# Decoder layer with self-attention, cross-attention and a quantised gated feed-forward

A Trainium2 kernel in raw Bass, and a series of changes to it. Each change is traced through the code, then its result is given.

The kernel runs a decoder layer on five engine programs: causal self-attention over 16 heads and 4 batches, cross-attention over 8 heads, then a feed-forward block on quantised activations and sign weights. Most matmul operands are kept as a high and a low float32r half, and `SPLIT` names the three half-by-half products that are accumulated in PSUM. The tensor engine fills the eight banks, the scalar engine copies out high halves, and the vector and GpSimd engines subtract to get low halves; the residual stays in `acc`. Most large buffers are placed by byte offset in one slab through `plan.at`, so tensors of different phases share bytes. Explicit semaphores such as `scores_full`, `logits_ready` and `k_lo` count items and tiles and order the engines.

## The inputs

The reference program's inputs, by name, type and shape:

~~~text
x: float32 [4, 512, 512]
ctx_2048: float32 [4, 512, 512]
L0_attn_W_K: float32 [16, 128, 512]
L0_attn_W_Q: float32 [16, 128, 512]
L0_attn_W_V: float32 [16, 128, 512]
L0_attn_W_O: float32 [512, 2048]
L0_xattn_gamma: float32 []
L0_ffn_W_g: float32 [2048, 512]
L0_ffn_W_u: float32 [2048, 512]
L0_ffn_W_d: float32 [512, 2048]
~~~

## The kernel

This version passes the check below. Parts that the changes do not touch are left out, as marked.

~~~python
import math
from contextlib import ExitStack
from dataclasses import dataclass
import numpy as np
import concourse.bass as bass
from concourse import mybir
F32 = mybir.dt.float32
F32R = mybir.dt.float32r
BF16 = mybir.dt.bfloat16
ALU = mybir.AluOpType
ACT = mybir.ActivationFunctionType
AX = mybir.AxisListType
P = 128
B, S, D = 4, 512, 512
H, DH = 16, 128
XH, XD = 8, 64
HID = 2048
NT = S // P
NC = D // P
NHT = HID // P
SPLIT = ((0, 0), (0, 1), (1, 0))
SCALE = 1.0 / math.sqrt(DH)
XSCALE = 1.0 / math.sqrt(XD)
MASKED = -1.0e10
LN_EPS = 1e-5
FFN_EPS = 1e-8
ROUND = 1.5 * 2.0 ** 23
def chunk_of(x, c):
    return x.rearrange("p (n c) -> p c n", c=NC)[:, c, :]
class Norm:
    def __init__(self, ctx, nc, name):
        sb = lambda n, shape: ctx.enter_context(nc.sbuf_tensor(f"{name}_{n}", shape, F32))
# ... lines 33 to 36 left out
        sem = lambda n: ctx.enter_context(nc.semaphore(f"{name}_{n}"))
# ... lines 38 to 42 left out
def wait_apart(eng, k, sem, value):
    if not isinstance(value, int):
        if eng.engine not in k.wait_value:
            k.wait_value[eng.engine] = eng.alloc_register("wait_value")
        eng.reg_mov(k.wait_value[eng.engine], value)
        value = k.wait_value[eng.engine]
    eng.wait_ge(k.ready, 1)
    eng.wait_ge(sem, value)
# ... lines 51 to 54 left out
class Plan:
    K = 1024
    def __init__(self, ctx, nc, kib):
        self.nc = nc
        self.slab = ctx.enter_context(nc.sbuf_tensor("plan", [P, kib * self.K // 4], F32))
        self.base = nc.sbuf_base - kib * self.K
    def at(self, name, kib, shape, dt=F32):
        return self.nc.alloc_sbuf_tensor_at(name, shape, dt, offset=self.base + kib * self.K)
# ... lines 63 to 69 left out
class ContextRows:
    def __init__(self, ctx, nc, context, gamma):
        sb = lambda n, shape: ctx.enter_context(nc.sbuf_tensor(n, shape, F32))
        sem = lambda n: ctx.enter_context(nc.semaphore(n))
        self.context, self.gamma_in = context, gamma
        self.tiles = context.rearrange("b (t p) d -> p (b t) d", p=P)
        self.kept = nc.dram_tensor("context_halves", (B, S, 2, D), F32).ap()
# ... lines 77 to 86 left out
    def load_tile(self, sp, b, t):
        sp.dma_start(self.nat[t][:], self.tiles[:, bass.ds(b * NT + t, 1), :].rearrange("p o d -> p (o d)")).then_inc(self.nat_loaded[t], 16)
    def load_split_tile(self, sp, n):
        sp.dma_start(self.pair[:, 1, :], self.tiles[:, bass.ds(n, 1), :].rearrange("p o d -> p (o d)")).then_inc(self.split_loaded, 16)
# ... lines 91 to 100 left out
    def keep_halves(self, sp, halves, k, n):
        wait_apart(sp, k, self.split_done, n + 2)
        sp.dma_start(self.kept_tiles[:, bass.ds(n, 1), :, :].rearrange("p o k d -> p (o k) d"), halves[:].bitcast(F32)).then_inc(self.halves_kept, 16)
# ... lines 104 to 107 left out
    def load_gamma(self, sp):
        sp.dma_start(self.gamma[:], self.gamma_in[None, :].to_broadcast([P, 1])).then_inc(self.gamma_loaded, 16)
class Signs:
    def __init__(self, ctx, nc):
        sem = lambda n: ctx.enter_context(nc.semaphore(n))
        self.gu = [nc.dram_tensor(f"sign_{n}_kept", (P, NC, HID), BF16).ap() for n in ("g", "u")]
        self.d = nc.dram_tensor("sign_d_kept", (P, NHT * D), F32).ap()
        self.kept, self.loaded = sem("signs_kept"), sem("signs_loaded")
    def make_room(self, plan):
        self.gT, self.uT = [plan.at(f"w{n}T", 76 + 16 * i, [P, NC, HID], BF16) for i, n in enumerate("gu")]
    def load_part(self, sp, n):
        c, half = n // 2, slice(n % 2 * HID // 2, (n % 2 + 1) * HID // 2)
        for out, x in ((self.gT, self.gu[0]), (self.uT, self.gu[1])):
            sp.dma_start(out[:, c, half], x[:, c, half]).then_inc(self.loaded, 16)
def norm_stats(nc, dve, k, norm, tiles, eps, n, first=False):
    if not first:
        wait_apart(dve, k, norm.done, n)
# ... lines 125 to 128 left out
def norm_var(nc, dve, k, norm, eps, n):
# ... lines 130 to 133 left out
    dve.wait_ge(norm.aggr_done, n + 1)
    nc.vector.tensor_scalar(norm.var[:], norm.mv[:, :, 1], eps, None, ALU.add).then_inc(norm.var_ready, 1)
def norm_apply(nc, dve, norm, tiles, outs, n, each=False):
    dve.wait_ge(norm.rstd_ready, n + 1)
    for t, x in enumerate(tiles):
# ... lines 139 to 154 left out
def norm_tiles(acc, b):
    return [acc[:, b * NT + t, :] for t in range(NT)]
def norm_gpsimd(nc, pool, norm, minus_half, n):
    pool.wait_ge(norm.var_ready, n + 1)
    nc.gpsimd.tensor_tensor(norm.rstd[:], norm.var[:], minus_half[:], ALU.pow).then_inc(norm.rstd_ready, 1)
def attention(nc, ctx, plan, banks, x_in, wk, wq, wv, wo, wg, wu, wd, acc, signs, rows, k, norm, cross):
    x_v = x_in.rearrange("b (t p) d -> p (b t) d", p=P)
    E, R = 4, 32
    AHEAD = 3
    ITEMS = H * B
    BEGIN = ["x0", "x1", "x2", "x3", "k0", "x4", "x5", "q0", "x6", "x7", "v0", "s0",
             "k1", "x8", "x9", "q1", "x10", "x11", "v1", "s1",
             "k2", "x12", "x13", "q2", "x14", "x15", "v2", "s2"]
    s_at = [sum(P * (u + 1) for u in range(t)) for t in range(NT)]
    NPAIR = P * NT * (NT + 1) // 2
    NPROB = NT * (NT + 1) // 2
    PCOLS, VCOLS = NPROB * R, NT * R
    SLAB = PCOLS + VCOLS
    p_at = [sum(NT - u for u in range(j)) for j in range(NT)]
    TURNS = ((0, 0, 1), (1, 0, 2), (2, 0, 2), (2, 2, 1), (3, 0, 2), (3, 2, 2))
    sb = lambda n, shape, dt=F32: ctx.enter_context(nc.sbuf_tensor(n, shape, dt))
    sem = lambda n: ctx.enter_context(nc.semaphore(n))
    halves_of = lambda n, kib, step, shape: [plan.at(f"{n}_{p}", kib + step * i, shape, F32R) for i, p in enumerate(("hi", "lo"))]
    raw = dict(zip(("wk", "wq", "wv", "wo"), rows.nat))
    xT = halves_of("xT", 0, 32, [P, NC, B * S])
    wT = {n: halves_of(f"{n}T", kib, 2, [P, D]) for n, kib in (("wk", 64), ("wq", 68), ("wv", 72), ("wo", 84))}
    w_turned = {n: plan.at(f"{n}_turned", 76 + 2 * i, [P, D]) for i, n in enumerate(raw)}
    kT = halves_of("kT", 88, 2, [P, S])
    qT = halves_of("qT", 92, 2, [P, S])
    zT = [halves_of("zT", 96, 2, [P, S]), halves_of("zT_last", 88, 2, [P, S])]
    probs = plan.at("probs", 100, [P, NPAIR])
    turned = plan.at("turned", 105, [P, E, SLAB])
    placed = [plan.at("placed", 112, [P, E, SLAB]), plan.at("placed_last", 76, [P, E, SLAB])]
    f_turned = plan.at("f_turned", 119, [P, D])
    sign_gu = [plan.at(f"sign_{n}", 121 + i, [P, NC, P], BF16) for i, n in enumerate("gu")]
    sign_d = plan.at("sign_d", 123, [P, D])
    halves = plan.at("ctx_halves", 125, [P, 2, D], F32R)
    pT = [halves_of(f"pT{i}", 129 + 10 * i, 5, [P, E, PCOLS]) for i in range(2)]
    v = [halves_of(f"v{i}", 149 + 4 * i, 2, [P, NT, E, R]) for i in range(2)]
    raw_ffn = rows.pair
    low = sb("neg_max", [P, B, NT])
    total = sb("prob_sum", [P, B, NT])
    recip = sb("prob_recip", [P, B, NT])
    scratch = [nc.dram_tensor(f"turned_scratch{i}", (P, E, SLAB), F32).ap() for i in range(2)]
    k_bank, q_bank, v_bank, z_bank = banks[0:4]
    s_bank = banks[4:8]
    FIRST = ITEMS - B
    Z_BANK = (z_bank, k_bank, z_bank, k_bank)
    X_BANK = {t: s_bank[t] if t < NT else (z_bank, s_bank[0], z_bank, s_bank[1])[t % NT] for t in range(B * NT)}
    x_loaded = [sem(f"x_loaded{t}") for t in range(B * NT)]
    w_loaded = {n: sem(f"{n}_loaded") for n in raw}
    w_turn = {n: sem(f"{n}_turn_done") for n in raw}
    w_hi = {n: sem(f"{n}_hi") for n in raw}
    w_lo = {n: sem(f"{n}_lo") for n in raw}
    f_loaded = {n: sem(f"{n}_loaded") for n in ("wg", "wu", "wd")}
    f_turn, signed, signs_kept = sem("ffn_turned"), sem("ffn_signed"), signs.kept
    xt_full, xt_hi, xt_lo = sem("xt_full"), sem("xt_hi"), sem("xt_lo")
    k_full, k_hi, k_lo = sem("k_full"), sem("k_hi"), sem("k_lo")
    q_full, q_hi, q_lo = sem("q_full"), sem("q_hi"), sem("q_lo")
    v_full, v_turn = sem("v_full"), sem("v_turned")
    scores_full, logits_ready, exp_done = sem("scores_full"), sem("logits_ready"), sem("exp_done")
    p_turn, written, landed = sem("probs_turned"), sem("turned_written"), sem("turned_landed")
    recip_ready = sem("recip_ready")
    pv_hi, p_lo, v_lo = sem("probs_values_hi"), sem("probs_lo"), sem("values_lo")
    z_full, z_hi, z_lo = sem("z_full"), sem("z_hi"), sem("z_lo")
    o_full, o_added = sem("o_full"), sem("o_added")
    def landed_probs(i):
        return placed[i][:, :, 0:PCOLS]
    def landed_values(i):
        return placed[i][:, :, PCOLS:SLAB].rearrange("p a (j s) -> p j a s", j=NT)
    def load_projection(eng, name, w, h):
        w_h = w[bass.ds(h, 1), :, :].rearrange("o (a s) (e j) -> e s (o a) j", s=R, e=E)
        for e in range(E):
            eng.dma_start(raw[name][e * R:(e + 1) * R, :].rearrange("s (a j) -> s a j", a=E),
                          w_h[e]).then_inc(w_loaded[name], 16)
    def load_output(eng, h):
        for e in range(E):
            eng.dma_start(raw["wo"][e * R:(e + 1) * R, :].rearrange("s (g r) -> s g r", r=R),
                          wo[:, bass.ds(h * DH + e * R, R)].rearrange("(g s) r -> s g r", s=R)).then_inc(w_loaded["wo"], 16)
    def load_gate_up(eng, name, h):
        w, slot = {"wg": (wg, 0), "wu": (wu, 1)}[name]
        w_h = w[bass.ds(h * P, P), :].rearrange("(a s) (e j) -> e s a j", s=R, e=E)
        for e in range(E):
            eng.dma_start(raw_ffn[e * R:(e + 1) * R, slot, :].rearrange("s (a j) -> s a j", a=E),
                          w_h[e]).then_inc(f_loaded[name], 16)
    def load_down(eng, h):
        for e in range(E):
            eng.dma_start(raw_ffn[e * R:(e + 1) * R, 0, :].rearrange("s (g r) -> s g r", r=R),
                          wd[:, bass.ds(h * P + e * R, R)].rearrange("(g s) r -> s g r", s=R)).then_inc(f_loaded["wd"], 16)
    def sync(sp):
        def exchange(i, par, loads=None, landing=0):
            sp.wait_ge(p_turn, i + 1)
            sp.dma_start(scratch[par], turned[:]).then_inc(written, 16)
# ... lines 248 to 250 left out
            if landing:
                sp.wait_ge(w_lo["wo"], H)
            elif not isinstance(i, int):
                sp.wait_ge(p_lo, i)
            elif i > 0:
                sp.wait_ge(p_lo, min(i, FIRST + 2))
            for c in range(E):
                sp.dma_start(placed[landing][c * R:(c + 1) * R, :, :],
                             scratch[par][:, c, :].rearrange("(a r) x -> r a x", a=E)).then_inc(landed, 16)
        def load_x(t):
            sp.dma_start(acc[:, t, :], x_v[:, t, :]).then_inc(x_loaded[t], 16)
# ... lines 262 to 338 left out
    def by_chunk(x):
        return x.rearrange("p (a c s) -> p c a s", a=E, c=NC)
# ... lines 341 to 346 left out
    def gpsimd(pool):
        def weight_lo(name, n):
            pool.wait_ge(w_hi[name], n)
            tmp, out = weight_views(name, 1)
            hi = weight_views(name, 0)[1]
            nc.gpsimd.tensor_tensor(out, tmp, hi.bitcast(F32), ALU.subtract).then_inc(w_lo[name], 1)
        def halves_lo(i, par, landing=0):
            pool.wait_ge(pv_hi, i * 2 + 1)
# ... lines 355 to 371 left out
                rows.split(nc, pool, halves, k, h)
        with pool.Fori(0, H - 1) as h:
            for b in range(B):
                step(h, b)
        weight_lo("wo", H)
        halves_lo(FIRST + 1, 1)
        pool.wait_ge(v_full, ITEMS)
        cross.clear_values(pool)
        halves_lo(FIRST + 2, 0, 1)
        norm_gpsimd(nc, pool, norm, k.minus_half, 0)
        halves_lo(FIRST + 3, 1)
        rows.split(nc, pool, halves, k, H - 1)
        pool.wait_ge(rows.split_done, H + 1)
        cross.begin_gpsimd(pool)
    def tensor(pe):
        def project(name, b, bank, full):
            w = wT[name]
            n = 0
            for wp, xp in SPLIT:
                for c in range(NC):
                    n += 1
                    last = nc.tensor.matmul(bank[:], w[wp][:, c * P:(c + 1) * P], xT[xp][:, c, b * S:(b + 1) * S],
                                            start=(n == 1), stop=(n == 3 * NC))
            last.then_inc(full, 1)
        def scores():
            for t in range(NT):
                for n, (qp, kp) in enumerate(SPLIT):
                    last = nc.tensor.matmul(s_bank[t][:, 0:(t + 1) * P], qT[qp][:, t * P:(t + 1) * P],
                                            kT[kp][:, 0:(t + 1) * P], start=(n == 0), stop=(n == 2))
                last.then_inc(scores_full, 1)
        def values_product(i, b, bank):
            if not isinstance(i, int):
                pe.wait_ge(z_lo, i + 1)
            elif i > FIRST + 1:
                pe.wait_ge(z_lo, i)
            else:
                pe.wait_ge(z_lo, FIRST + 1)
            pe.wait_ge(v_lo, i + 1)
            pe.wait_ge(p_lo, i + 1)
            n = 0
            for j in range(NT):
                for vp, pp in SPLIT:
                    n += 1
                    last_mm = nc.tensor.matmul(bank[:, j * P:S].rearrange("p (t a s) -> p t a s", a=E, s=R),
                                               v[b % 2][vp][:, j].rearrange("p a s -> p (a s)"),
                                               pT[b % 2][pp][:].rearrange("p a (n s) -> p n a s", s=R)[:, p_at[j]:p_at[j] + NT - j],
                                               start=(n == 1), stop=(n == 3 * NT))
            last_mm.then_inc(z_full, 1)
        def output_product(i, second=0):
            pe.wait_ge(z_lo, i + 2)
            for t in range(NT):
                if isinstance(i, int) and i > FIRST:
                    pe.wait_ge(o_added, (i - 1) * NT + (t + 1))
                for n, (zp, wp) in enumerate(SPLIT):
                    last_mm = nc.tensor.matmul(s_bank[t][:], zT[second][zp][:, t * P:(t + 1) * P], wT["wo"][wp][:],
                                               start=(n == 0), stop=(n == 2))
                last_mm.then_inc(o_full, 1)
        pe.wait_ge(k.ready, 1)
        for name in BEGIN:
            what, n = name[0], int(name[1:])
            if what == "x":
                pe.wait_ge(x_loaded[n], 16)
                if n in (5, 7):
                    pe.wait_ge(xt_lo, (n + 1) // 3)
                elif n > NT and n % 2 == 0:
                    pe.wait_ge(xt_lo, n - 1)
                elif n > 2 * NT:
                    pe.wait_ge(logits_ready, (n // NT - 1) * NT)
# ... lines 440 to 442 left out
            elif what == "s":
                pe.wait_ge(q_lo, n + 1)
                pe.wait_ge(xt_lo, (n + 2) * NT)
                scores()
            else:
                full, free, bank = {"k": (k_full, k_lo, k_bank), "q": (q_full, q_lo, q_bank), "v": (v_full, v_turn, v_bank)}[what]
                if n == 0:
                    pe.wait_ge(w_lo["w" + what], 1)
                else:
                    pe.wait_ge(free, n)
                pe.wait_ge(xt_lo, (n + 1) * NT)
                project("w" + what, n, bank, full)
        def step(h, b):
# ... lines 456 to 459 left out
            if new:
                pe.wait_ge(w_lo["wk"], h + 2)
            project("wk", nb, k_bank, k_full)
            values_product(i, b, z_bank)
            pe.wait_ge(q_lo, i + AHEAD)
            if new:
                pe.wait_ge(w_lo["wq"], h + 2)
            project("wq", nb, q_bank, q_full)
            if b == 0:
                pe.wait_ge(w_lo["wo"], h + 1)
            pe.wait_ge(logits_ready, i * NT + AHEAD * NT)
            output_product(i)
            pe.wait_ge(v_turn, i + AHEAD)
            if new:
                pe.wait_ge(w_lo["wv"], h + 2)
            project("wv", nb, v_bank, v_full)
            pe.wait_ge(k_lo, i + AHEAD + 1)
# ... lines 477 to 491 left out
        scores()
        pe.wait_ge(w_lo["wo"], H)
        values_product(FIRST, 0, Z_BANK[0])
        values_product(FIRST + 1, 1, Z_BANK[1])
# ... lines 496 to 513 left out
    def scalar(act):
        def hi(out, bank, done):
            nc.scalar.copy(out, bank[:]).then_inc(done, 1)
        def weight_hi(name, n):
            act.wait_ge(w_turn[name], n)
            tmp, out = weight_views(name, 0)
            nc.scalar.copy(out, tmp).then_inc(w_hi[name], 1)
        def exps(i, par):
            for t in range(NT):
# ... lines 523 to 542 left out
        for name in BEGIN:
            what, n = name[0], int(name[1:])
            if what == "x":
# ... lines 546 to 548 left out
                nc.scalar.copy(xT[0][:, :, n * P:(n + 1) * P],
                               X_BANK[n][:].rearrange("p (c n) -> p c n", n=P)).then_inc(xt_hi, 1)
                if n == 3:
                    weight_hi("wq", 1)
# ... lines 553 to 592 left out
        act.wait_ge(k_full, ITEMS)
        hi(kT[0][:], k_bank, k_hi)
        weight_hi("wo", H)
        halves_hi(FIRST + 1, 1)
        act.wait_ge(q_full, ITEMS)
        hi(qT[0][:], q_bank, q_hi)
        sign(H - 1, 0)
        exps(FIRST + 3, 3)
# ... lines 601 to 614 left out
    def vector(dve):
        def lo(parts, bank, hi_done, n, done):
            dve.wait_ge(hi_done, n)
            nc.vector.tensor_tensor(parts[1][:], bank[:], parts[0][:].bitcast(F32), ALU.subtract).then_inc(done, 1)
        def turn_views(out, x, chunked):
            if not chunked:
                return out, x
            return out.rearrange("p (a c s) -> p a c s", a=E, c=NC), x.rearrange("p (a r c) -> p a c r", a=E, c=NC)
        def turn_weight(name, n):
            if not isinstance(n, int) or n > 1:
                dve.wait_ge(w_lo[name], n - 1)
            dve.wait_ge(w_loaded[name], n * (16 * E))
            nc.vector.transpose(*turn_views(w_turned[name][:], raw[name][:], name != "wo")).then_inc(w_turn[name], 1)
        def turn_ffn(name, h, m):
            dve.wait_ge(signed, h * 3 + m + 1)
            dve.wait_ge(f_loaded[name], h * (16 * E) + 16 * E)
            nc.vector.transpose(*turn_views(f_turned[:], raw_ffn[:, m % 2, :], m < 2)).then_inc(f_turn, 1)
        def rows_of_scores(i, par):
            for t in range(NT):
                wait_apart(dve, k, scores_full, i * NT + (t + 1))
                n = (t + 1) * P
                nc.vector.tensor_tensor_reduce(
                    out=probs[:, s_at[t]:s_at[t] + n], in0=s_bank[t][:, 0:n],
                    in1=k.mask[:, S - n:S], scale=-SCALE, scalar=3.0e38, op0=ALU.add, op1=ALU.min,
                    accum_out=low[:, par, t:t + 1]).then_inc(logits_ready, 1)
        def turn_probs(i, par):
            for t, j, n in TURNS:
                dve.wait_ge(exp_done, i * NT + (t + 1))
                at = s_at[t] + j * P
                first = p_at[j] + t - j
                step = p_at[j + 1] - 1 - p_at[j] if n == 2 else 1
                last = nc.vector.transpose(
                    turned[:, :, 0:PCOLS].rearrange("p c (n s) -> p n c s", s=R)[:, first:first + step * (n - 1) + 1:step],
                    probs[:, at:at + n * P].rearrange("p (n c r) -> p n c r", c=E, r=R))
            last.then_inc(p_turn, 1)
        def turn_v(i, par):
            dve.wait_ge(v_full, i + 1)
            if not isinstance(i, int) or i > 0:
                dve.wait_ge(written, i * 16)
# ... lines 654 to 657 left out
        for name in BEGIN:
            what, n = name[0], int(name[1:])
            if what == "x":
# ... lines 661 to 666 left out
                if n == 8:
                    turn_weight("wo", 1)
                dve.wait_ge(xt_hi, n + 1)
                cols = slice(n * P, (n + 1) * P)
                nc.vector.tensor_tensor(xT[1][:, :, cols], X_BANK[n][:].rearrange("p (c n) -> p c n", n=P),
                                        xT[0][:, :, cols].bitcast(F32), ALU.subtract).then_inc(xt_lo, 1)
            elif what == "k":
                lo(kT, k_bank, k_hi, n + 1, k_lo)
            elif what == "q":
                if n > 0:
                    turn_probs(n - 1, (n - 1) % 2)
                lo(qT, q_bank, q_hi, n + 1, q_lo)
            elif what == "v":
                turn_v(n, n % 2)
            elif what == "s":
                rows_of_scores(n, n)
        def add_outputs(i, b):
# ... lines 684 to 686 left out
            for t in range(NT):
                dve.wait_ge(o_full, i * NT + (t + 1))
                nc.vector.scalar_tensor_tensor(out=acc[:, b * NT + t, :], in0=s_bank[t][:], scalar=recip[:, b, t:t + 1],
                                               in1=acc[:, b * NT + t, :], op0=ALU.mult, op1=ALU.add).then_inc(o_added, 1)
        def step(h, b):
            i = h * B + b
# ... lines 693 to 710 left out
        def z_lo_of(b):
            lo(zT[b % 2], Z_BANK[b], z_hi, FIRST + b + 1, z_lo)
# ... lines 713 to 768 left out
def cross_attention(nc, ctx, plan, bank, acc, source, norm1, quant, signs, k):
    S_AHEAD, PT_AHEAD = 10, NT - 2
    NORM1_STATS, NORM1_VAR = (17, 21, 25, 29), 30
    nat, nat_loaded = source.nat, source.nat_loaded
    ITEMS, UNITS = B * XH, B * XH * NT
    PAIRS = XH // 2
    sb = lambda n, shape, dt=F32: ctx.enter_context(nc.sbuf_tensor(n, shape, dt))
    sem = lambda n: ctx.enter_context(nc.semaphore(n))
# ... lines 777 to 796 left out
    BEGIN_BANKS = (bank[1], bank[2], bank[3], bank[0])
    def bank_of(v):
        return BEGIN_BANKS[v % 4] if v < S_AHEAD else score_bank[v % 2]
    def ahead(b, h, d):
        return b + (h + d) // XH, (h + d) % XH
    QUANT_FROM = B - 2
    GAP = 2 * NT + 1
    NQ_AT, AMAX_AT = GAP + NT, 2 * (GAP + NT)
    LEVELS_AT = AMAX_AT + NT
    SCALE_AT = LEVELS_AT + 1
    ROUND_AT, TURN_AT = SCALE_AT + NT, SCALE_AT + 2 * NT
    def exists(n, limit):
        return 0 <= n < limit
    def values_follow(b, h):
        return h % 2 == 1 and exists(b + 1, B)
    def pair_ends(b, h):
        return h % 2 == 1 and exists(b * XH + h, ITEMS - 1)
    def value_bank(b, pair):
        return score_bank[pair % 2] if b < 0 else pt_bank[NT - 1]
    def is_item(b, h, *item):
        return (b, h) == item
    def normalises(b):
        return b + 2 < B
    def tile_of(b, t):
        return acc[:, b * NT + t, :]
# ... lines 822 to 825 left out
    def load_item(sp, b, h):
        source.load_halves(sp, cp, b, h)
# ... lines 828 to 834 left out
    def begin_sync(sp):
# ... lines 836 to 838 left out
        for h in (2, 3):
            sp.wait_ge(scores_full, (h - 1) * NT)
            load_item(sp, 0, h)
            load_queries(sp, 0, h)
    def sync(sp):
        def step(b, h):
            m = b * XH + h
            if exists(m + 4, ITEMS):
                nb, nh = ahead(b, h, 4)
                wait_apart(sp, k, scores_full, m * NT + 3 * NT)
                load_item(sp, nb, nh)
                load_queries(sp, nb, nh)
# ... lines 851 to 862 left out
    def apply_norm(dve, b, t):
        tile = tile_of(b, t)
        nc.vector.tensor_scalar(tile, tile, norm1.mv[:, t, 0:1], norm1.rstd[:, t:t + 1], ALU.subtract, ALU.mult).then_inc(applied, 1)
    def queries_lo(pool, b, pair):
        wait_apart(pool, k, x_hi, b * PAIRS + pair)
        nc.gpsimd.tensor_tensor(x_parts[:, 1, :].bitcast(F32R), tile_of(b, pair), x_parts[:, 0, :], ALU.subtract).then_inc(x_lo, 1)
# ... lines 869 to 873 left out
    def begin_gpsimd(pool):
        queries_lo(pool, 0, 1)
        normalise(pool, 0, 0)
        normalise(pool, 1, 1)
        norm_gpsimd(nc, pool, norm1, k.minus_half, 1)
        pool.wait_ge(norm1.rstd_ready, 2)
    def gpsimd(pool):
        def step(b, h):
# ... lines 882 to 893 left out
            if pair_ends(b, h):
                wait_apart(pool, k, z_scaled, b * PAIRS + (h // 2 + 3))
                tile = tile_of(b, h // 2)
                nc.gpsimd.tensor_tensor(tile, z_gamma[:], tile, ALU.add).then_inc(z_added, 1)
            if normalises(b) and h == XH - 1:
                norm_gpsimd(nc, pool, norm1, k.minus_half, b + 2)
# ... lines 900 to 911 left out
    def scores_tile(pe, b, h, t, v):
# ... lines 913 to 922 left out
        for p in range(2):
            last = nc.tensor.matmul(bank_of(v)[:], xs[h % 2][:, t * P:(t + 1) * P], cp[h % 2][:, p, :],
                                    start=(p == 0), stop=(p == 1))
        last.then_inc(scores_full, 1)
    def scores(pe, v):
        if v < 2:
            pe.wait_ge(vt_lo, v + 3)
        scores_tile(pe, 0, v // NT, v % NT, v)
    def turn_probs(pe, u, jt, q):
        if jt == 0:
            pe.wait_ge(probs_ready, u + NT)
        for t in range(NT):
            lt = nc.tensor.transpose(pt_bank[jt][:, t * P:(t + 1) * P], probs[q][:, t, jt * P:(jt + 1) * P], k.ident[:])
        lt.then_inc(pt_full, 1)
    def begin_tensor(pe):
# ... lines 938 to 941 left out
        pe.wait_ge(zeroed, 1)
    def tensor(pe):
        def step(b, h):
            m = b * XH + h
            par, pair = h % 2, h // 2
            for j in range(NT):
                u = m * NT + j
                if exists(u + PT_AHEAD, UNITS):
                    nh = ahead(b, h, (j + PT_AHEAD) // NT)[1]
                    jt = (j + PT_AHEAD) % NT
                    if jt == NT - 1 and par == 0:
                        if values_follow(b, 1) or h == 0:
                            pe.wait_ge(vt_lo, (b + 1) * PAIRS + pair)
                    turn_probs(pe, u + PT_AHEAD, jt, nh % 4)
                if exists(u + S_AHEAD, UNITS):
                    nb, nh = ahead(b, h, (j + S_AHEAD) // NT)
                    scores_tile(pe, nb, nh, (j + S_AHEAD) % NT, u + S_AHEAD)
                if j == 0 and par == 0:
                    pe.wait_ge(z_scaled, b * PAIRS + (pair + 1))
                    pe.wait_ge(vt_lo, b * PAIRS + (pair + 1))
                pe.wait_ge(pt_lo, u + 1)
                for n, (vp, pp) in enumerate(SPLIT):
                    lt = nc.tensor.matmul(z_bank[pair % 2][:], val[vp][:, j, pair, 2 * par:2 * par + 2, :].rearrange("p a d -> p (a d)"),
                                          pT[pp][:, j, :], start=(par == 0 and j == 0 and n == 0),
                                          stop=(par == 1 and j == NT - 1 and n == 2))
                if par == 1 and j == NT - 1:
                    lt.then_inc(z_full, 1)
                if j == NT - 1 and values_follow(b, h):
                    transpose_pair(pe, b, pair)
        batches(pe, step)
    def values_of(x, pair):
        return x[:, :, pair, 0:4:3, :]
    def transposed(b, pair):
        return value_bank(b, pair)[:].rearrange("p (a c d) -> p a c d", a=NT, c=2)
    def pair_hi(act, b, pair):
        act.wait_ge(vt_full, (b + 1) * PAIRS + (pair + 1))
        nc.scalar.copy(values_of(val[0], pair), transposed(b, pair)).then_inc(vt_hi, 1)
    def values_hi(act, pair):
        pair_hi(act, -1, pair)
# ... lines 981 to 995 left out
    def turned_hi(act, u, jt):
        act.wait_ge(pt_full, u + 1)
        nc.scalar.copy(pT[0][:, jt, :], pt_bank[jt][:]).then_inc(pt_hi, 1)
# ... lines 999 to 1007 left out
    def scalar(act):
        def step(b, h):
# ... lines 1010 to 1023 left out
            if pair_ends(b, h):
                act.wait_ge(z_full, b * PAIRS + (h // 2 + 1))
                act.wait_ge(z_added, b * PAIRS + (h // 2 + 1))
                nc.scalar.activation(z_gamma[:], z_bank[h // 2 % 2][:], ACT.Copy, scale=source.gamma[:, 0:1]).then_inc(z_scaled, 1)
        batches(act, step)
    def pair_lo(dve, b, pair):
# ... lines 1030 to 1032 left out
    def values_lo(dve, pair):
        pair_lo(dve, -1, pair)
# ... lines 1035 to 1044 left out
    def tile_max(dve, v, q, t):
        dve.wait_ge(scores_full, v + 1)
        nc.vector.tensor_reduce(negmax[:, q, t:t + 1], bank_of(v)[:], AX.X, ALU.max, negate=True).then_inc(max_ready, 1)
    def row_max(dve, v):
        tile_max(dve, v, v // NT, v % NT)
    def turned_lo(dve, u, jt):
        dve.wait_ge(pt_hi, u + 1)
        nc.vector.tensor_tensor(pT[1][:, jt, :], pt_bank[jt][:], pT[0][:, jt, :].bitcast(F32), ALU.subtract).then_inc(pt_lo, 1)
    def reciprocals(dve, m, q):
        dve.wait_ge(exp_done, m * NT + NT)
        nc.vector.reciprocal(recip[:, q, :], total[:, q, :]).then_inc(recip_ready, 1)
# ... lines 1056 to 1081 left out
    def vector(dve):
# ... lines 1083 to 1137 left out
        nc.vector.scalar_tensor_tensor(out=tile, in0=z_bank[(PAIRS - 1) % 2][:], scalar=source.gamma[:, 0:1], in1=tile,
                                       op0=ALU.mult, op1=ALU.add).then_inc(z_added, 1)
    begin = CrossBegin(cp, begin_sync, clear_values, apply_norm, begin_gpsimd, transpose_values, scores, begin_tensor,
                       values_hi, first_queries_hi, begin_scalar, values_lo, first_queries_lo, row_max, begin_vector)
    end = CrossEnd(exp_done, UNITS, pt_full, z_scaled, z_added, B * PAIRS, lambda h: ((B - 1) * XH + h + 1) * NT)
    return Programs(sync, gpsimd, tensor, scalar, vector), begin, end
class Quantiser:
    E, R = 4, 32
    def __init__(self, ctx, nc, plan, acc, k, norm2, norm_q):
        sb = lambda n, shape, dt=F32: ctx.enter_context(nc.sbuf_tensor(n, shape, dt))
        sem = lambda n: ctx.enter_context(nc.semaphore(n))
# ... lines 1149 to 1159 left out
        self.x_scratch = nc.dram_tensor("x_turned_scratch", (P, self.E, NC * NT * self.R), BF16).ap()
        self.step_scratch = nc.dram_tensor("steps_scratch", (P, self.R), F32).ap()
# ... lines 1162 to 1166 left out
    def tiles_of(self, b):
        return norm_tiles(self.acc, b)
    def normed(self, b, t):
        return self.acc[:, b * NT + t, :]
    def hat(self, b, t):
        return self.xhat[:, t, :]
# ... lines 1173 to 1180 left out
    def apply(self, dve, norm, out, b, t):
        apply_tile(self.nc, dve, norm, self.normed(b, t), out(b, t), t, b)
    def tile_amax(self, dve, b, t):
        if t == 0:
            dve.wait_ge(self.norm_q.done, b + 1)
        last = self.nc.vector.tensor_reduce(self.amax[:, t:t + 1], self.xhat[:, t, :], AX.X, ALU.max, apply_absolute_value=True)
        if t == NT - 1:
            last.then_inc(self.amax_ready, 1)
    def levels(self, dve, b):
        if b == 0:
            dve.wait_ge(self.cleared, 1)
        dve.wait_ge(self.amax_ready, b + 1)
        self.nc.vector.tensor_scalar(self.steps[b % 2][:, 0:NT], self.amax[:], 1.0 / 127.0, None, ALU.mult)
        self.nc.vector.reciprocal(self.per_unit[:], self.amax[:]).then_inc(self.recip_done, 1)
        dve.wait_ge(self.recip_done, b + 1)
        self.nc.vector.tensor_scalar(self.per_unit[:], self.per_unit[:], 127.0, None, ALU.mult).then_inc(self.per_unit_ready, 1)
    def scale_tile(self, dve, b, t):
        if t == 0:
# ... lines 1199 to 1201 left out
        last = self.nc.vector.tensor_scalar(self.scaled[:, t, :], self.xhat[:, t, :], self.per_unit[:, t:t + 1], ROUND,
                                            ALU.mult, ALU.add)
        if t == NT - 1:
            last.then_inc(self.scaled_ready, 1)
    def round_tile(self, dve, b, t):
        if t == 0:
            dve.wait_ge(self.scaled_ready, b + 1)
        last = self.nc.vector.tensor_scalar(self.xq[:, t, :], self.scaled[:, t, :], ROUND, 127.0, ALU.subtract, ALU.min)
        if t == NT - 1:
            last.then_inc(self.xq_ready, 1)
    def turn_steps(self, dve, b):
        dve.wait_ge(self.per_unit_ready, b + 1)
        self.nc.vector.transpose(self.steps_turned[:], self.steps[b % 2][:]).then_inc(self.step_turn, 1)
    def turn_tile(self, dve, b, t):
        if t == 0:
            dve.wait_ge(self.xq_ready, b + 1)
        last = self.nc.vector.transpose(self.turned[:, :, :, t, :].rearrange("p g c r -> p c g r"),
                                        self.xq[:, t, :].rearrange("p (g r c) -> p c g r", g=self.E, c=NC))
        if t == NT - 1:
            last.then_inc(self.x_turn, 1)
    def send(self, sp, b):
        sp.wait_ge(self.step_turn, b + 1)
        sp.dma_start(self.step_scratch, self.steps_turned[:]).then_inc(self.written, 16)
        sp.wait_ge(self.x_turn, b + 1)
        sp.dma_start(self.x_scratch, self.turned[:].rearrange("p g c t r -> p g (c t r)")).then_inc(self.written, 16)
        sp.wait_ge(self.written, (b + 1) * 32)
    def land(self, sp, b):
        for g in range(self.E):
            sp.dma_start(self.xqT[b % 2][g * self.R:(g + 1) * self.R, :, :, :].rearrange("r a c x -> r a (c x)"),
                         self.x_scratch[:, g, :].rearrange("(a r) x -> r a x", a=self.E)).then_inc(self.xqt_landed, 16)
        sp.dma_start(self.row_step[b % 2][:].rearrange("p (a x) -> p a x", a=self.E),
                     self.step_scratch.rearrange("(a r) x -> a (r x)", a=self.E)[:, 0:P][None, :, :].to_broadcast([P, self.E, P])
                     ).then_inc(self.row_landed, 16)
def ffn(nc, ctx, plan, bank, acc, signs, out, quant, k, norm3, end):
    out_v = out.rearrange("b (t p) d -> p (b t) d", p=P)
    gT, uT = signs.gT, signs.uT
    E, R = quant.E, quant.R
    TILES = B * NHT
    SETS = 5
    AHEAD_FROM = TILES - 8
    sem = lambda n: ctx.enter_context(nc.semaphore(n))
    wdT = plan.at("wdT_f32r", 0, [P, NHT * D], F32R)
    gate = [plan.at(f"gate{i}", 32 + 2 * i, [P, S]) for i in range(2)]
    silu = [plan.at(f"silu{i}", 36 + 2 * i, [P, S]) for i in range(2)]
    prod = [plan.at(f"prod{i}", 40 + 2 * i, [P, S]) for i in range(2)]
    pT = [[plan.at(f"prod{i}_{p}", 44 + 4 * i + 2 * n, [P, S], F32R) for n, p in enumerate(("hi", "lo"))] for i in range(SETS)]
    g_bank, u_bank, y_bank = bank[0:2], bank[2:4], bank[4:8]
    wd_loaded = [sem(f"wd_loaded{t}") for t in range(0, NHT, 4)]
    gu_full, gate_ready, silu_ready, prod_ready = sem("gu_full"), sem("gate_ready"), sem("silu_ready"), sem("prod_ready")
    p_hi, p_lo, down_done = sem("p_hi"), sem("p_lo"), sem("down_done")
    y_full, y_added, stored = sem("y_full"), sem("y_added"), sem("stored")
    shifted = sem("norm3_shifted")
    shift = ctx.enter_context(nc.sbuf_tensor("norm3_shift", [P, NT], F32))
    def tokens(x):
        return x.rearrange("p (a t r) -> p a t r", a=E, r=R)
    def wait_down(eng, n):
        b, t = divmod(n, NHT)
        if t == NHT - 1:
            eng.wait_ge(y_full, (b + 1) * NT)
        else:
            eng.wait_ge(down_done, b * (NHT - 1) + t + 1)
    def sync(sp):
        def load_down(q):
            sp.wait_ge(end.pt_full, end.item_turned(NT + q))
            for t in range(4 * q, 4 * q + 4):
                sp.dma_start(wdT[:, t * D:(t + 1) * D].bitcast(F32), signs.d[:, t * D:(t + 1) * D]).then_inc(wd_loaded[q], 16)
        for q in range(3):
            load_down(q)
        quant.send(sp, 0)
        quant.land(sp, 0)
        load_down(3)
        for b in range(B):
            if b + 1 < B:
                quant.send(sp, b + 1)
                if b > 0:
                    sp.wait_ge(gate_ready, b * NHT)
                quant.land(sp, b + 1)
            if b > 0:
                sp.wait_ge(norm3.done, b)
                sp.dma_start(out_v[:, (b - 1) * NT:b * NT, :], acc[:, (b - 1) * NT:b * NT, :]).then_inc(stored, 16)
        for t in range(NT):
            sp.wait_ge(norm3.done, B + t)
            sp.dma_start(out_v[:, (B - 1) * NT + t, :], acc[:, (B - 1) * NT + t, :]).then_inc(stored, 16)
        sp.wait_ge(stored, 16 * (B - 1 + NT))
    N2_VAR, NQ_VAR, N3_VAR = 1, 4, 12
    def gpsimd(pool):
# ... lines 1288 to 1304 left out
    def tensor(pe):
        def gate_up(n):
            b, t = divmod(n, NHT)
            if t == 0:
                pe.wait_ge(quant.xqt_landed, (b + 1) * 16 * E)
            if n == 0:
                pe.wait_ge(signs.loaded, 16 * 2 * 2 * NC)
                pe.wait_ge(end.z_scaled, end.pairs + 1)
                pe.wait_ge(end.exp_done, end.scored)
            if n == 1:
                pe.wait_ge(end.z_added, end.pairs + 1)
            if n >= 2:
                pe.wait_ge(prod_ready, n - 1)
            for w, to in ((gT, g_bank[n % 2]), (uT, u_bank[n % 2])):
                for c in range(NC):
                    last = nc.tensor.matmul(to[:].rearrange("p (a x) -> p a x", a=E), w[:, c, t * P:(t + 1) * P],
                                            quant.xqT[b % 2][:, :, c, :], start=(c == 0), stop=(c == NC - 1))
            last.then_inc(gu_full, 1)
        def down_part(n, y):
            b, t = divmod(n, NHT)
            pe.wait_ge(p_lo, n + 1)
            if b == 0 and t % 4 == 0 and y == 0:
                pe.wait_ge(wd_loaded[t // 4], 16 * 4)
            if t == 0 and b > 0:
                pe.wait_ge(y_added, (b - 1) * NT + y + 1)
            for p in range(2):
                last = nc.tensor.matmul(y_bank[y][:], pT[n % SETS][p][:, y * P:(y + 1) * P], wdT[:, t * D:(t + 1) * D],
                                        start=(t == 0 and p == 0), stop=(t == NHT - 1 and p == 1))
            if t == NHT - 1:
                last.then_inc(y_full, 1)
            elif y == NT - 1:
                last.then_inc(down_done, 1)
        def down(n, parts=range(NT)):
            for y in parts:
                down_part(n, y)
        gate_up(0)
        gate_up(1)
        for n in range(AHEAD_FROM):
            gate_up(n + 2)
            down(n)
        for n in range(AHEAD_FROM, AHEAD_FROM + 3):
            gate_up(2 * n + 2 - AHEAD_FROM)
            down(n, (0, 1))
            gate_up(2 * n + 3 - AHEAD_FROM)
            down(n, (2, 3))
        LAST = TILES - 1
        for y in (0, 1):
            for n in range(AHEAD_FROM + 3, LAST):
                down_part(n, y)
        for y in (0, 1):
            down_part(LAST, y)
        for y in (2, 3):
            for n in range(AHEAD_FROM + 3, TILES):
                down_part(n, y)
    def scalar(act):
# ... lines 1360 to 1366 left out
        for t in range(NT):
            x = quant.tiles_of(B - 1)[t]
            act.wait_ge(shifted, t + 1)
            nc.scalar.activation(x, x, ACT.Identity, bias=shift[:, t:t + 1], scale=norm3.rstd[:, t:t + 1]).then_inc(norm3.done, 1)
    def vector(dve):
        def product(n):
# ... lines 1373 to 1377 left out
        def add_outputs(b):
            tiles = quant.tiles_of(b)
            for t in range(NT):
                dve.wait_ge(y_full, b * NT + t + 1)
                nc.vector.scalar_tensor_tensor(out=tiles[t], in0=y_bank[t][:], scalar=quant.steps[b % 2][:, t:t + 1],
                                               in1=tiles[t], op0=ALU.mult, op1=ALU.add).then_inc(y_added, 1)
        def last_output(t):
            x = quant.tiles_of(B - 1)[t]
            dve.wait_ge(y_full, (B - 1) * NT + t + 1)
            nc.vector.scalar_tensor_tensor(out=x, in0=y_bank[t][:], scalar=quant.steps[(B - 1) % 2][:, t:t + 1],
                                           in1=x, op0=ALU.mult, op1=ALU.add).then_inc(y_added, 1)
            if t == 0:
                dve.wait_ge(norm3.done, B - 1)
# ... lines 1391 to 1394 left out
            dve.wait_ge(norm3.aggr_done, B - 1 + t + 1)
            nc.vector.tensor_scalar(norm3.var[:, t:t + 1], norm3.mv[:, t, 1:2], LN_EPS, None, ALU.add).then_inc(norm3.var_ready, 1)
        def normed_tiles(step, norm, eps, b, t):
            if t == 0:
# ... lines 1399 to 1443 left out
        for n in range(TILES):
            b, t = divmod(n, NHT)
            if t == 0:
                dve.wait_ge(quant.row_landed, 16 * (b + 1))
            dve.wait_ge(gu_full, n + 1)
            nc.vector.tensor_tensor(gate[n % 2][:], g_bank[n % 2][:], quant.row_step[b % 2][:], ALU.mult).then_inc(gate_ready, 1)
            if b + 1 < B:
                quantise_beside(b + 1, t)
# ... lines 1452 to 1459 left out
class Constants:
    def __init__(self, ctx, nc):
        sb = lambda n, shape, dt=F32: ctx.enter_context(nc.sbuf_tensor(n, shape, dt))
# ... lines 1463 to 1469 left out
        self.cleared = ctx.enter_context(nc.semaphore("consts_cleared"))
        self.ready = ctx.enter_context(nc.semaphore("consts_ready"))
# ... lines 1472 to 1481 left out
def decoder_layer(nc, x, context, wk, wq, wv, wo, gamma, wg, wu, wd, out):
    with ExitStack() as ctx:
        acc = ctx.enter_context(nc.sbuf_tensor("acc", [P, B * NT, D], F32))
# ... lines 1485 to 1491 left out
        bank = [ctx.enter_context(nc.psum_tensor(f"bank{i}", [P, 512], F32)) for i in range(8)]
# ... lines 1493 to 1521 left out
_INS = ["x", "ctx_2048", "L0_attn_W_K", "L0_attn_W_Q", "L0_attn_W_V", "L0_attn_W_O", "L0_xattn_gamma",
        "L0_ffn_W_g", "L0_ffn_W_u", "L0_ffn_W_d"]
def kernel(**inputs):
# ... lines 1525 to 1528 left out
    for name in _INS:
# ... lines 1530 to 1533 left out
        args.append(nc.dram_tensor(f"in_{name}_dram", a.shape, mybir.dt.from_np(a.dtype), kind="ExternalInput").ap())
    out = nc.dram_tensor("out_dram", (B, S, D), F32, kind="ExternalOutput").ap()
# ... lines 1536 to 1539 left out
~~~

## The check

Each version is built for the chip and then run in the instruction-level simulator with its race detector on. The run must end, and the outputs must be finite and agree with the reference within bounds. A version can fail by a data race (a PSUM bank conflict among them), a semaphore race, a deadlock, NaN or inf, wrong values, a read of memory that it has not written, or a refusal by the build. The simulator fills memory that was never written with NaN and refuses most reads of bytes that still belong to an earlier tile.

## Change 1, to the kernel above

~~~diff
--- before.py
+++ after.py
@@ -179,7 +179,8 @@
     xT = halves_of("xT", 0, 32, [P, NC, B * S])
     wT = {n: halves_of(f"{n}T", kib, 2, [P, D]) for n, kib in (("wk", 64), ("wq", 68), ("wv", 72), ("wo", 84))}
     w_turned = {n: plan.at(f"{n}_turned", 76 + 2 * i, [P, D]) for i, n in enumerate(raw)}
-    kT = halves_of("kT", 88, 2, [P, S])
+    kT_both = plan.at("kT", 88, [P, 2, S], F32R)
+    kT = [kT_both[:, i, :] for i in range(2)]
     qT = halves_of("qT", 92, 2, [P, S])
     zT = [halves_of("zT", 96, 2, [P, S]), halves_of("zT_last", 88, 2, [P, S])]
     probs = plan.at("probs", 100, [P, NPAIR])
@@ -213,6 +214,7 @@
     q_full, q_hi, q_lo = sem("q_full"), sem("q_hi"), sem("q_lo")
     v_full, v_turn = sem("v_full"), sem("v_turned")
     scores_full, logits_ready, exp_done = sem("scores_full"), sem("logits_ready"), sem("exp_done")
+    masked = sem("first_masked")
     p_turn, written, landed = sem("probs_turned"), sem("turned_written"), sem("turned_landed")
     recip_ready = sem("recip_ready")
     pv_hi, p_lo, v_lo = sem("probs_values_hi"), sem("probs_lo"), sem("values_lo")
@@ -394,7 +396,10 @@
                                             start=(n == 1), stop=(n == 3 * NC))
             last.then_inc(full, 1)
         def scores():
-            for t in range(NT):
+            nc.tensor.matmul(s_bank[0][:, 0:2 * P].rearrange("p (k n) -> p k n", k=2), qT[0][:, 0:P], kT_both[:, :, 0:P],
+                             start=True, stop=False)
+            nc.tensor.matmul(s_bank[0][:, 0:P], qT[1][:, 0:P], kT[0][:, 0:P], start=False, stop=True).then_inc(scores_full, 1)
+            for t in range(1, NT):
                 for n, (qp, kp) in enumerate(SPLIT):
                     last = nc.tensor.matmul(s_bank[t][:, 0:(t + 1) * P], qT[qp][:, t * P:(t + 1) * P],
                                             kT[kp][:, 0:(t + 1) * P], start=(n == 0), stop=(n == 2))
@@ -633,9 +638,14 @@
             for t in range(NT):
                 wait_apart(dve, k, scores_full, i * NT + (t + 1))
                 n = (t + 1) * P
+                rest = k.mask[:, S - n:S]
+                if t == 0:
+                    rest = probs[:, s_at[0]:s_at[0] + P]
+                    nc.vector.tensor_tensor(rest, s_bank[0][:, P:2 * P], k.mask[:, S - P:S], ALU.add).then_inc(masked, 1)
+                    wait_apart(dve, k, masked, i + 1)
                 nc.vector.tensor_tensor_reduce(
                     out=probs[:, s_at[t]:s_at[t] + n], in0=s_bank[t][:, 0:n],
-                    in1=k.mask[:, S - n:S], scale=-SCALE, scalar=3.0e38, op0=ALU.add, op1=ALU.min,
+                    in1=rest, scale=-SCALE, scalar=3.0e38, op0=ALU.add, op1=ALU.min,
                     accum_out=low[:, par, t:t + 1]).then_inc(logits_ready, 1)
         def turn_probs(i, par):
             for t, j, n in TURNS:
~~~

The change computes the first score tile with one matmul over `kT_both` into 256 columns of `s_bank[0]` plus one accumulating matmul, and adds the second 128 columns and the mask into `probs` first. Two things are to be checked: whether columns `0:P` and `P:2 * P` of `s_bank[0]` together hold all three `SPLIT` products, and whether `masked` orders the write of `probs` before its read.

`SPLIT` is `((0, 0), (0, 1), (1, 0))`: q-hi by k-hi, q-hi by k-lo, q-lo by k-hi. The first matmul streams 2 × 128 columns of `kT_both[:, :, 0:P]` against `qT[0][:, 0:P]`, so `0:P` gets the first product and `P:2 * P` the second. Its `start=True` clears the bank's written bits and sets those of its 256 columns; the second matmul, with `start=False`, therefore adds q-lo by k-hi onto `0:P`, as the Trainium skill's PSUM page states. Both `kT` halves are slices of `kT_both`, so one tensor is written and read. Matmuls complete in program order (the skill's TensorE page), so the one `scores_full` increment covers both, and an item still gives 1 + 3 = `NT`.

In `rows_of_scores` the branch `t == 0` runs once per call. Its `tensor_tensor` writes columns `P:2 * P` plus the mask into `rest` and raises `masked` to `i + 1`; `wait_apart(dve, k, masked, i + 1)` then holds the reduce, which adds `0:P` in place, element by element. `logits_ready` comes from that reduce, so it follows both reads of the bank.

Verdict: it passes the check.

Result: the version passed the check.

## Change 2, on top of change 1

~~~diff
--- before.py
+++ after.py
@@ -179,8 +179,8 @@
     xT = halves_of("xT", 0, 32, [P, NC, B * S])
     wT = {n: halves_of(f"{n}T", kib, 2, [P, D]) for n, kib in (("wk", 64), ("wq", 68), ("wv", 72), ("wo", 84))}
     w_turned = {n: plan.at(f"{n}_turned", 76 + 2 * i, [P, D]) for i, n in enumerate(raw)}
-    kT_both = plan.at("kT", 88, [P, 2, S], F32R)
-    kT = [kT_both[:, i, :] for i in range(2)]
+    kT = halves_of("kT", 88, 2, [P, S])
+    kT_both = plan.at("kT_both", 88, [P, 2, S], F32R)
     qT = halves_of("qT", 92, 2, [P, S])
     zT = [halves_of("zT", 96, 2, [P, S]), halves_of("zT_last", 88, 2, [P, S])]
     probs = plan.at("probs", 100, [P, NPAIR])
~~~

The change allocates `kT` again as two tensors through `halves_of` and places `kT_both` as a third tensor at the same offset, 88 KiB. Two things are to be checked: whether `kT_both` covers exactly the bytes of the two `kT` halves in their order, and whether the first matmul of `scores` may read through `kT_both` bytes that are written through `kT`.

`halves_of("kT", 88, 2, [P, S])` calls `plan.at` twice. `S` is 512 four-byte elements, or 2 KiB a partition, so `kT_hi` takes 88 to 90 KiB and `kT_lo` 90 to 92 KiB. `kT_both` is `[P, 2, S]` at 88 KiB, 4 KiB a partition: index 0 of its middle dimension lies on `kT_hi`, index 1 on `kT_lo`. The addresses and their order agree.

The writers use the other names. The scalar engine fills the high half with `hi(kT[0][:], k_bank, k_hi)`, and the vector engine fills the low half through `lo(kT, k_bank, k_hi, n + 1, k_lo)`. No printed instruction writes through `kT_both`; its one use is the moving operand `kT_both[:, :, 0:P]` in `scores`.

When that first matmul reads, its bytes belong to the tensors that wrote them, starting with `kT_hi`. The simulator refuses a matmul's read of bytes that still belong to an earlier tile, so the run stops at this operand. A chip would fetch the right halves, since the addresses coincide; only the simulator's ownership rule is broken.

Verdict: it reads memory that it has not written, or goes out of bounds.

Result: the version read memory that it had not written, or went out of bounds.

~~~text
RuntimeError: Attempt to read data for sbuf tensor kT_both_88 (id: 82) accessed memory that's potentially conflicting with
  - kT_hi_86 (line 62, 
~~~

## Change 3, on top of change 1

~~~diff
--- before.py
+++ after.py
@@ -386,20 +386,20 @@
         pool.wait_ge(rows.split_done, H + 1)
         cross.begin_gpsimd(pool)
     def tensor(pe):
-        def project(name, b, bank, full):
+        def project(name, b, bank, full, first=False):
             w = wT[name]
             n = 0
             for wp, xp in SPLIT:
+                if first:
+                    pe.wait_ge((w_lo if wp else w_hi)[name], 1)
+                    pe.wait_ge(xt_lo if xp else xt_hi, NT)
                 for c in range(NC):
                     n += 1
                     last = nc.tensor.matmul(bank[:], w[wp][:, c * P:(c + 1) * P], xT[xp][:, c, b * S:(b + 1) * S],
                                             start=(n == 1), stop=(n == 3 * NC))
             last.then_inc(full, 1)
         def scores():
-            nc.tensor.matmul(s_bank[0][:, 0:2 * P].rearrange("p (k n) -> p k n", k=2), qT[0][:, 0:P], kT_both[:, :, 0:P],
-                             start=True, stop=False)
-            nc.tensor.matmul(s_bank[0][:, 0:P], qT[1][:, 0:P], kT[0][:, 0:P], start=False, stop=True).then_inc(scores_full, 1)
-            for t in range(1, NT):
+            for t in range(NT):
                 for n, (qp, kp) in enumerate(SPLIT):
                     last = nc.tensor.matmul(s_bank[t][:, 0:(t + 1) * P], qT[qp][:, t * P:(t + 1) * P],
                                             kT[kp][:, 0:(t + 1) * P], start=(n == 0), stop=(n == 2))
~~~

The change makes `scores` compute every tile in the `SPLIT` loop again, leaves `rows_of_scores` as it is, and gives `project` a `first` parameter with waits under it. Two things are to be checked: whether the waits ahead of each `project` call cover the halves it reads, and whether `s_bank[0][:, P:2 * P]` holds what `rows_of_scores` must add to the first tile.

`first` defaults to False and the printed `project` calls pass four arguments, so the new waits never execute. In the `BEGIN` list the first call of each kind waits for `w_lo["w" + what]` at 1 and every call waits for `xt_lo` at `(n + 1) * NT`. `weight_lo` waits for `w_hi` before it subtracts, and the vector engine waits for `xt_hi` before each `xt_lo`, so both halves are written. This place holds.

In `scores`, tile 0 now accumulates all three products into `s_bank[0][:, 0:P]`, and no matmul of `scores` writes `P:2 * P` of that bank. `start=True` clears written bits, not data, by the Trainium skill's PSUM page, so the old bytes stay readable. Ahead of `s0`, the last user of `s_bank[0]` is `x5`, since `X_BANK[5]` is `s_bank[0]`; the scalar copy reads it as four chunks of 128 columns. Columns `P:2 * P` are thus chunk 1 of a transposed input tile.

`rows_of_scores` still adds them to the mask and then to the complete scores. The term is finite and differs per key, so the softmax does not cancel it: the first 128 query rows get wrong attention weights.

Verdict: it gives wrong values.

Result: the version gave wrong values.

~~~text
output 0 (4, 512, 512): relative error 2.477e-02 (under 2e-2 is asked for); farthest at (1, 51, 499): -0.9499803781509399 for -0.6606589555740356
~~~
